# A change to a kernel

A Trainium2 kernel in Tile for eight cores. Each change is traced through the code before it is run; then its result is given, and at the end why.

## The inputs

From the reference program:

~~~python
kernel_name = 'mk_xattn_ffn_d2_seqx_r8_1b7051'
~~~

The reference program's inputs, by name, type and shape, before any split over the cores:

~~~text
x: bfloat16 [4, 512, 128]
ctx_1024: bfloat16 [4, 32, 128]
L0_xattn_Wq: bfloat16 [128, 128]
L0_xattn_bq: bfloat16 [128]
L0_xattn_Wk: bfloat16 [128, 128]
L0_xattn_bk: bfloat16 [128]
L0_xattn_Wv: bfloat16 [128, 128]
L0_xattn_bv: bfloat16 [128]
L0_xattn_Wo: bfloat16 [128, 128]
L0_xattn_bo: bfloat16 [128]
L0_ffn_We: bfloat16 [8, 128, 128]
L0_ffn_be: bfloat16 [8, 128]
L0_ffn_Wg: bfloat16 [128, 8]
L0_ffn_bg: bfloat16 [8]
L1_xattn_conv_w: bfloat16 [4, 128, 128]
L1_xattn_conv_b: bfloat16 [128]
L1_ffn_w_router: bfloat16 [8, 128]
L1_ffn_w1: bfloat16 [8, 128, 176]
L1_ffn_w2: bfloat16 [8, 176, 128]
L1_ffn_w3: bfloat16 [8, 128, 176]
~~~

## The kernel

This version passes the check below.

~~~python
import numpy as np
import concourse.bass as bass
from concourse import mybir
from concourse.libnrt import PhysicalAddress, get_dma_mask_from_physical, logical_to_physical_core_id
BF = mybir.dt.bfloat16
F32 = mybir.dt.float32
HF = mybir.dt.float16
ALU = mybir.AluOpType
ACTF = mybir.ActivationFunctionType
AX = mybir.AxisListType
EPS = 1e-5
STR = [1, 2, 4, 5, 6, 8, 9]
def input_shard_spec():
    return {
        "x": (("core_a", "core_b"), "hbm", None),
        "ctx_1024": (("core_a", "core_b"), None, None),
    }
def _tables():
    p = np.arange(128)
    eye = np.eye(128, dtype=np.float32)
    h = np.arange(16)
    mk = ((p[:, None] // 8) == h[None, :]).astype(np.float32)
    mv = (h[None, None, :] == 4 * np.arange(4)[None, :, None] + (p[:, None, None] // 32)).astype(np.float32)
    ob = np.repeat(mv, 8, axis=2).reshape(128, 512)
    base = np.concatenate([eye, mk, ob], axis=1)
    ns = -((np.arange(512)[None, :] // 32) == h[:, None]).astype(np.float32)
    lo = np.zeros((128, 14), np.float32)
    for i, c in enumerate(STR):
        e = (128 * c) // 176
        lo[:, i] = (128 * c + p) < 176 * (e + 1)
        lo[:, 7 + i] = 1 - lo[:, i]
    tau = 4 * (p % 32) + p // 32
    par = []
    for pid in range(8):
        hh = pid % 2
        s = 8 if hh == 0 else 32
        sa = (p[:, None] == p[None, :] + s).astype(np.float32)
        sb = (p[:, None] == p[None, :] + s - 128).astype(np.float32)
        e2 = np.zeros((128, 128), np.float32)
        e1 = np.zeros((128, 128), np.float32)
        if hh == 1:
            e2[np.arange(32), 96 + np.arange(32)] = 1.0
        else:
            e1[np.arange(8), 120 + np.arange(8)] = 1.0
        par.append(np.concatenate([sa, sb, e2, e1, lo, eye[:, tau]], axis=1))
    return base.astype(np.float16), ns.astype(np.float16), np.stack(par).astype(np.float16)
def kernel(tc, ins, outs):
    nc = tc.nc
    out = outs[0]
    base_np, ns_np, par_np = _tables()
    base_d = nc.inline_tensor(base_np, name="cbase")
    ns_d = nc.inline_tensor(ns_np, name="cnsel")
    par_d = nc.inline_tensor(par_np, name="cpar")
    V, S, T, G = nc.vector, nc.scalar, nc.tensor, nc.gpsimd
    with (
        tc.sbuf_pool(name="cst", bufs=1) as cp,
        tc.psum_pool(name="psa", bufs=4) as psa,
        tc.psum_pool(name="psb", bufs=3) as psb,
        tc.psum_pool(name="psf", bufs=1) as psf,
        tc.manual_schedule(engines={mybir.EngineType.Activation, mybir.EngineType.DVE, mybir.EngineType.PE}),
    ):
        def bankA(j, name, shape, dt=F32):
            return psa.tile(shape, dt, name=f"{name}{j}", tag="A")
        def bankB(j, name, shape, dt=F32):
            return psb.tile(shape, dt, name=f"{name}{j}", tag="B")
        warm = psf.tile([128, 512], F32, name="warm")
        def fill(cols):
            while cols > 0:
                n = min(cols, 512)
                T.matmul(warm[:, 0:n], lhsT=zt[:, 0:128], rhs=zt[:, 0:n], start=True, stop=True)
                cols -= n
        def sb(name, shape, dt=HF):
            return cp.tile(shape, dt, name=name)
        S.preload_act_table_set("natural_log_exp_and_others")
        def ld(name, shape, src, dt=BF, eng=nc.sync):
            t = cp.tile(shape, dt, name=name)
            eng.dma_start(out=t[:], in_=src)
            return t
        xin = ld("xin", [128, 2, 128], ins["x"].rearrange("b (j p) d -> p (b j) d", p=128))
        base = ld("base", [128, 656], base_d[:, :], HF)
        eye = base[:, 0:128]
        mk = base[:, 128:144]
        ob = base[:, 144:656].rearrange("p (g c) -> p g c", g=4)
        ctx = ld("ctx", [32, 128], ins["ctx_1024"].rearrange("b k d -> (b k) d"))
        wk_ = ld("Wk", [128, 128], ins["L0_xattn_Wk"][:, :])
        wq_ = ld("Wq", [128, 128], ins["L0_xattn_Wq"][:, :])
        nsel_t = ld("nsel", [16, 512], ns_d[:, :], HF)
        nsel = nsel_t[:].rearrange("p (g c) -> p g c", g=4)
        wv_ = ld("Wv", [128, 128], ins["L0_xattn_Wv"][:, :])
        wo_ = ld("Wo", [128, 128], ins["L0_xattn_Wo"][:, :])
        wg = ld("Wg", [128, 8], ins["L0_ffn_Wg"][:, :])
        we = ld("We", [128, 8, 128], ins["L0_ffn_We"].rearrange("e d o -> d e o"))
        cw = ld("cw", [128, 4, 128], ins["L1_xattn_conv_w"].rearrange("k d o -> d k o"))
        wr8 = ld("wr8", [8, 128], ins["L1_ffn_w_router"][:, :])
        w1 = ld("w1", [128, 8, 176], ins["L1_ffn_w1"].rearrange("e d h -> d e h"))
        w3 = ld("w3", [128, 8, 176], ins["L1_ffn_w3"].rearrange("e d h -> d e h"))
        w2 = ld("w2", [128, 11, 128], ins["L1_ffn_w2"].rearrange("e h d -> (e h) d").rearrange("(c p) d -> p c d", p=128))
        w1f = w1[:].rearrange("p e h -> p (e h)")
        w3f = w3[:].rearrange("p e h -> p (e h)")
        def ldrow(name, n, src):
            return ld(name, [1, n], src, eng=nc.gpsimd)
        bk = ldrow("bk", 128, ins["L0_xattn_bk"].rearrange("(o d) -> o d", o=1))
        bq = ldrow("bq", 128, ins["L0_xattn_bq"].rearrange("(o d) -> o d", o=1))
        bv = ldrow("bv", 128, ins["L0_xattn_bv"].rearrange("(o d) -> o d", o=1))
        bo = ldrow("bo", 128, ins["L0_xattn_bo"].rearrange("(o d) -> o d", o=1))
        be = ld("be", [8, 128], ins["L0_ffn_be"][:, :], eng=nc.gpsimd)
        bg = ldrow("bg", 8, ins["L0_ffn_bg"].rearrange("(o d) -> o d", o=1))
        cb = ldrow("cb", 128, ins["L1_xattn_conv_b"].rearrange("(o d) -> o d", o=1))
        pid = nc.gpsimd.partition_id()
        par = sb("par", [128, 654])
        nc.gpsimd.dma_start(out=par[:], in_=par_d[bass.ds(pid, 1), :, :].rearrange("a p c -> p (a c)"))
        sha = par[:, 0:128]
        shb = par[:, 128:256]
        e2 = par[0:32, 256:384]
        e1 = par[0:8, 384:512]
        eyeq = par[:, 526:654]
        ptid = nc.tensor.partition_id()
        zt = sb("zt", [128, 512], BF)
        V.memset(zt[:], 0.0)
        fill(1664)
        ones = sb("ones", [1, 128])
        V.memset(ones[:], 1.0)
        epst = sb("epst", [128, 1], F32)
        V.memset(epst[:], EPS)
        mhalf = sb("mhalf", [128, 1], F32)
        V.memset(mhalf[:], -0.5)
        recv = sb("recv", [8, 9, 128])
        V.memset(recv[:, 8, :], 0.0)
        def ln_stats(src, nm):
            st = sb(nm + "st", [128, 6], F32)
            V.bn_stats(out=st[:], in_=src)
            mvt = sb(nm + "mv", [128, 2], F32)
            V.bn_aggr(out=mvt[:], in_=st[:])
            return mvt
        def ln_rstd(mvt, nm, pool=False):
            rs = sb(nm + "rs", [128, 1], F32)
            if pool:
                G.tensor_tensor(out=rs[:], in0=mvt[:, 1:2], in1=epst[:], op=ALU.add)
                G.tensor_tensor(out=rs[:], in0=rs[:], in1=mhalf[:], op=ALU.pow)
                return rs
            lv = sb(nm + "lv", [128, 1], F32)
            S.activation(lv[:], mvt[:, 1:2], ACTF.Ln, bias=epst[:, 0:1])
            S.activation(rs[:], lv[:], ACTF.Exp, scale=-0.5)
            return rs
        def ln_apply(src, mvt, rs, nm, eng=V):
            xn = sb(nm + "xn", [128, 128])
            eng.tensor_scalar(out=xn[:], in0=src, scalar1=mvt[:, 0:1], scalar2=rs[:, 0:1], op0=ALU.subtract, op1=ALU.mult)
            return xn
        def transp(j, xn, nm, eng=V):
            pt = bankB(j, nm + "pt", [128, 128], HF)
            T.transpose(pt[:], xn[:], eye)
            t = sb(nm + "T", [128, 128])
            if eng is V:
                V.tensor_copy(t[:], pt[:])
            else:
                S.copy(t[:], pt[:])
            return t
        def kv_setup():
            ctp = bankB(0, "ctp", [128, 4, 32])
            T.matmul(ctp[:], lhsT=ctx[:], rhs=eye[0:32, 0:32].unsqueeze(1).to_broadcast([32, 4, 32]), start=True, stop=True)
            yield
            ctxT = sb("ctxT", [128, 128])
            V.tensor_copy(ctxT[:], ctp[:].rearrange("p a k -> p (a k)"))
            kp = bankB(1, "kp", [128, 32])
            T.matmul(kp[:], lhsT=wk_[:], rhs=ctxT[:, 0:32], start=True, stop=False)
            T.matmul(kp[:], lhsT=bk[:], rhs=ones[:, 0:32], start=False, stop=True)
            yield
            kf = sb("kf", [128, 16, 32])
            V.tensor_tensor(out=kf[:], in0=kp[:].unsqueeze(1).to_broadcast([128, 16, 32]),
                            in1=mk.unsqueeze(2).to_broadcast([128, 16, 32]), op=ALU.mult)
            W["kf"] = kf
            yield
            vp = bankB(1, "vp", [128, 128])
            T.matmul(vp[:], lhsT=ctxT[:], rhs=wv_[:], start=True, stop=False)
            T.matmul(vp[:], lhsT=ones[:], rhs=bv[:], start=False, stop=True)
            yield
            vb = sb("vb", [128, 4, 128])
            V.tensor_tensor(out=vb[:], in0=vp[:].unsqueeze(1).to_broadcast([128, 4, 128]), in1=ob, op=ALU.mult)
            W["vb"] = vb
            yield
        W = {}
        x2 = [None, None]
        ln3 = [None, None]
        def weighted(j, nm, yb, w):
            ya = sb(f"{nm}ya{j}", [128, 4, 128])
            yc = [sb(f"{nm}yc{j}{i}", [128, 2, 128]) for i in range(2)]
            for e in range(4):
                S.activation(ya[:, e, :], yb[0][:, e, :], ACTF.Copy, scale=w[:, e:e + 1])
            for i in range(2):
                V.tensor_tensor(out=yc[i][:], in0=yb[1][:, 2 * i:2 * i + 2, :], in1=w[:, 4 + 2 * i:6 + 2 * i].unsqueeze(2).to_broadcast([128, 2, 128]), op=ALU.mult)
            return [ya[:, 0, :], ya[:, 1, :], yc[0][:, 0, :], yc[0][:, 1, :], ya[:, 2, :], yc[1][:, 0, :], yc[1][:, 1, :], ya[:, 3, :]]
        def accum(acc, parts, last):
            for i, r in enumerate(parts):
                T.matmul(acc[:], lhsT=eye, rhs=r, start=(i == 0), stop=False)
            T.matmul(acc[:], lhsT=last[0][:], rhs=last[1][:], start=False, stop=True)
        def layer0(j):
            xj = xin[:, j, :]
            mvt = ln_stats(xj, f"a{j}")
            yield
            rs = ln_rstd(mvt, f"a{j}")
            xn = ln_apply(xj, mvt, rs, f"a{j}")
            yield
            xnT = transp(j, xn, f"a{j}", V if j == 0 else S)
            yield
            qp = bankB(j, "qp", [128, 128])
            T.matmul(qp[:], lhsT=bq[:], rhs=ones[:], start=True, stop=False)
            T.matmul(qp[:], lhsT=wq_[:], rhs=xnT[:], start=False, stop=True)
            qT = sb(f"qT{j}", [128, 128])
            S.copy(qT[:], qp[:])
            yield
            kf = W["kf"]
            sp = bankA(j, "sp", [128, 16, 32])
            T.matmul(sp[:].rearrange("p h k -> p (h k)"), lhsT=qT[:], rhs=kf[:].rearrange("p h k -> p (h k)"), start=True, stop=True)
            m = sb(f"m{j}", [128, 16])
            V.tensor_reduce(out=m[:], in_=sp[:], axis=AX.X, op=ALU.max)
            yield
            stp = bankA(j, "stp", [128, 4, 128])
            for g in range(4):
                T.matmul(stp[:, g, :], lhsT=kf[:, 4 * g:4 * g + 4, :].rearrange("p h k -> p (h k)"), rhs=qT[:], start=(g == 0), stop=False)
            yield
            mtp = bankB(j, "mtp", [16, 128], HF)
            T.transpose(mtp[:], m[:], eye)
            mT = sb(f"mT{j}", [16, 128])
            V.tensor_copy(mT[:], mtp[:])
            yield
            for g in range(4):
                T.matmul(stp[:, g, :], lhsT=nsel[:, g, :], rhs=mT[:], start=False, stop=(g == 3))
            pT = sb(f"pT{j}", [128, 4, 128])
            S.activation(pT[:], stp[:], ACTF.Exp, scale=float(1.0 / np.sqrt(8.0)))
            yield
            nd = bankA(j, "nd", [128, 128])
            for g in range(4):
                T.matmul(nd[:], lhsT=ob[:, g, :], rhs=pT[:, g, :], start=(g == 0), stop=(g == 3))
            rl = sb(f"rl{j}", [128, 128], F32)
            S.activation(rl[:], nd[:], ACTF.Ln)
            rd = sb(f"rd{j}", [128, 128], F32)
            S.activation(rd[:], rl[:], ACTF.Exp, scale=-1.0)
            yield
            num = bankB(j, "num", [128, 128])
            for g in range(4):
                T.matmul(num[:], lhsT=W["vb"][:, g, :], rhs=pT[:, g, :], start=(g == 0), stop=(g == 3))
            yield
            ap = bankB(j, "ap", [128, 128])
            T.matmul(ap[:], lhsT=ones[:], rhs=bo[:], start=True, stop=False)
            oT = sb(f"oT{j}", [128, 128])
            V.tensor_tensor(out=oT[:], in0=num[:], in1=rd[:], op=ALU.mult)
            T.matmul(ap[:], lhsT=oT[:], rhs=wo_[:], start=False, stop=True)
            yield
            x1 = sb(f"x1{j}", [128, 128], F32)
            V.tensor_tensor(out=x1[:], in0=ap[:], in1=xj, op=ALU.add)
            mvt = ln_stats(x1[:], f"b{j}")
            yield
            rs = ln_rstd(mvt, f"b{j}")
            xn2 = ln_apply(x1[:], mvt, rs, f"b{j}")
            yield
            lp = bankB(j, "lp", [128, 8])
            T.matmul(lp[:], lhsT=ones[:], rhs=bg[:], start=True, stop=False)
            xn2T = transp(j, xn2, f"b{j}", S if j == 0 else V)
            yield
            T.matmul(lp[:], lhsT=xn2T[:], rhs=wg[:], start=False, stop=True)
            mx = sb(f"mx{j}", [128, 8], F32)
            V.max(mx[:], lp[:])
            nl = sb(f"nl{j}", [128, 1], F32)
            V.tensor_scalar(out=nl[:], in0=mx[:, 0:1], scalar1=-1.0, scalar2=None, op0=ALU.mult)
            ex = sb(f"ex{j}", [128, 8], F32)
            S.activation(ex[:], lp[:], ACTF.Exp, bias=nl[:, 0:1])
            yield
            yb = [bankA(j, f"y{hb}", [128, 4, 128]) for hb in range(2)]
            for hb in range(2):
                T.matmul(yb[hb][:], lhsT=xn2T[:], rhs=we[:, 4 * hb:4 * hb + 4, :], start=True, stop=True)
            yield
            w = sb(f"gw{j}", [128, 8], F32)
            sm = sb(f"sm{j}", [128, 1], F32)
            V.scalar_tensor_tensor(out=w[:], in0=lp[:], scalar=mx[:, 1:2], in1=ex[:], op0=ALU.is_ge, op1=ALU.mult, accum_out=sm[:])
            w16 = sb(f"w16{j}", [128, 8])
            G.tensor_copy(w16[:], w[:])
            rsm = sb(f"rsm{j}", [128, 1], F32)
            V.reciprocal(rsm[:], sm[:])
            yield
            evac = weighted(j, "a", yb, w)
            yield
            wtp = bankB(j, "wtp", [8, 128])
            T.matmul(wtp[:], lhsT=w16[:], rhs=eye, start=True, stop=True)
            wT = sb(f"wT{j}", [8, 128])
            V.tensor_copy(wT[:], wtp[:])
            yield
            yp = bankB(j, "yp", [128, 128])
            accum(yp, evac, last=(wT, be))
            yield
            x2j = sb(f"x2{j}", [128, 128], F32)
            V.scalar_tensor_tensor(out=x2j[:], in0=yp[:], scalar=rsm[:, 0:1], in1=x1[:], op0=ALU.mult, op1=ALU.add)
            x2[j] = x2j
            mvt = ln_stats(x2j[:], f"c{j}")
            yield
            rs = ln_rstd(mvt, f"c{j}")
            ln3[j] = ln_apply(x2j[:], mvt, rs, f"c{j}")
            yield
        def interleave(*gens):
            gens = list(gens)
            while gens:
                for g in list(gens):
                    try:
                        next(g)
                        fill(FILL)
                    except StopIteration:
                        gens.remove(g)
        G0, G1, GK = layer0(0), layer0(1), kv_setup()
        wr = sb("wr", [128, 8])
        c3T = sb("c3T", [128, 8, 4])
        def router():
            wrp = bankB(1, "wrp", [128, 8])
            T.matmul(wrp[:], lhsT=wr8[:], rhs=eye[0:8, 0:8], start=True, stop=True)
            S.copy(wr[:], wrp[:])
        def conv1():
            c3p = bankB(0, "c3p", [128, 32], HF)
            T.transpose(c3p[:], ln3[0][0:32, :], eye[0:32, 0:32])
            S.copy(c3T[:].rearrange("p r k -> p (r k)"), c3p[:])
        def steps(seq):
            for t in seq.split():
                if t == "0":
                    next(G0)
                elif t == "1":
                    next(G1)
                elif t == "k":
                    next(GK)
                elif t == "r":
                    router()
                elif t == "c":
                    conv1()
                else:
                    fill(int(t))
        steps("0 1 k 800 k 0 1")
        steps("0 k 1 320 0 k 128")
        steps("0 1 256 0 0 k 128 1 0 1 384 r 1")
        steps("0 1 0 384 0 128 1 1 0 256 1")
        steps("0 640 0 512 1 384 0 0 256 1 0 1 256 1 0 1 1 0 0 1 384 0 1 1")
        steps("512 0 c 512 1 640 1")
        w2x = sb("w2x", [128, 14, 128], BF)
        mlo = sb("mlo", [128, 14], F32)
        G.tensor_copy(mlo[:], par[:, 512:526])
        for i, c in enumerate(STR):
            for k in (0, 7):
                G.tensor_scalar(out=w2x[:, i + k, :], in0=w2[:, c, :], scalar1=mlo[:, i + k:i + k + 1], scalar2=None, op0=ALU.mult)
        cvp = bankB(0, "cvp", [8, 128])
        T.matmul(cvp[:], lhsT=ones[:, 0:8], rhs=cb[:], start=True, stop=False)
        for k in range(4):
            T.matmul(cvp[:], lhsT=c3T[:, :, k], rhs=cw[:, k, :], start=False, stop=(k == 3))
        comp = sb("comp", [8, 128])
        S.copy(comp[:], cvp[:])
        rcv = recv[:, 0:8, :]
        with tc.collective(replica_groups=[list(range(8))], shared_outs=[rcv], sems=1) as cc:
            inc = cc.remote_dma_broadcast_einops(rcv, comp[:], remote_sem=cc.sems[0], repeat="R p f -> S p R f")
            cc.wait_inc(cc.sems[0], inc, acquire=[rcv])
        mine = [sb(f"mine{j}", [128, 128], BF) for j in (0, 1)]
        every = [sb(f"every{k}", [32, n, 512], BF) for k, n in enumerate((8, 4, 4))]
        for k in range(3):
            G.memset(every[k][:].rearrange("p r f -> p (r f)").bitcast(F32), 0.0)
        ces = [(c, e) for e in range(8) for c in range(11) if 176 * e < 128 * (c + 1) and 176 * (e + 1) > 128 * c]
        class L1:
            def __init__(t, j):
                t.j = j
            def x3_(t):
                j = t.j
                shp = bankB(j, "shp", [128, 128])
                T.matmul(shp[:], lhsT=sha, rhs=ln3[j][:], start=True, stop=False)
                if j == 0:
                    T.matmul(shp[:], lhsT=shb, rhs=ln3[1][:], start=False, stop=True)
                else:
                    T.matmul(shp[:], lhsT=e2, rhs=ctx[:], start=False, stop=False)
                    T.matmul(shp[:], lhsT=e1, rhs=recv[:, bass.ds(ptid + 1, 1), :].rearrange("p a d -> p (a d)"), start=False, stop=True)
                t.x3 = sb(f"x3{j}", [128, 128], F32)
                V.tensor_tensor(out=t.x3[:], in0=shp[:], in1=x2[j][:], op=ALU.add)
            def bn(t):
                t.stt = sb(f"d{t.j}st", [128, 6], F32)
                V.bn_stats(out=t.stt[:], in_=t.x3[:])
            def ag(t):
                j = t.j
                t.mv = sb(f"d{j}mv", [128, 2], F32)
                V.bn_aggr(out=t.mv[:], in_=t.stt[:])
                t.rs = ln_rstd(t.mv, f"d{j}", pool=(j == 1))
                if j == 0:
                    S.preload_act_table_set("silu_and_others")
            def xn(t):
                t.xn4 = ln_apply(t.x3[:], t.mv, t.rs, f"d{t.j}", V if t.j == 0 else G)
            def xt(t):
                t.xT = transp(t.j, t.xn4, f"d{t.j}", V if t.j == 0 else S)
            def lg(t):
                t.lp = bankB(t.j, "l4p", [128, 8])
                T.matmul(t.lp[:], lhsT=t.xT[:], rhs=wr[:], start=True, stop=True)
            def gate1(t):
                j = t.j
                t.mx = sb(f"mx4{j}", [128, 8], F32)
                V.max(t.mx[:], t.lp[:])
                t.df = sb(f"df4{j}", [128, 8], F32)
                V.tensor_scalar(out=t.df[:], in0=t.lp[:], scalar1=t.mx[:, 0:1], scalar2=None, op0=ALU.subtract)
                t.mk = sb(f"mk4{j}", [128, 8], F32)
                V.tensor_scalar(out=t.mk[:], in0=t.lp[:], scalar1=t.mx[:, 1:2], scalar2=None, op0=ALU.is_ge)
                t.th = sb(f"th4{j}", [128, 8], F32)
                S.activation(t.th[:], t.df[:], ACTF.Tanh, scale=0.5)
            def gate2(t):
                j = t.j
                t.dn = sb(f"dn4{j}", [128, 8], F32)
                G.tensor_scalar(out=t.dn[:], in0=t.th[:], scalar1=-1.0, scalar2=1.0, op0=ALU.mult, op1=ALU.add)
                t.up = sb(f"up4{j}", [128, 8], F32)
                G.tensor_scalar(out=t.up[:], in0=t.th[:], scalar1=1.0, scalar2=None, op0=ALU.add)
            def gate2r(t):
                V.reciprocal(t.dn[:], t.dn[:])
            def gate3(t):
                j = t.j
                t.ex = sb(f"ex4{j}", [128, 8], F32)
                t.sm = sb(f"sm4{j}", [128, 1], F32)
                V.scalar_tensor_tensor(out=t.ex[:], in0=t.up[:], scalar=1.0, in1=t.dn[:], op0=ALU.mult, op1=ALU.mult, accum_out=t.sm[:])
                t.wu = sb(f"gu4{j}", [128, 8], F32)
                G.tensor_tensor(out=t.wu[:], in0=t.mk[:], in1=t.ex[:], op=ALU.mult)
            def gate3r(t):
                t.rsm = sb(f"rsm4{t.j}", [128, 1], F32)
                V.reciprocal(t.rsm[:], t.sm[:])
                t.w = sb(f"gw4{t.j}", [128, 8], F32)
                G.tensor_scalar(out=t.w[:], in0=t.wu[:], scalar1=t.rsm[:, 0:1], scalar2=None, op0=ALU.mult)
            def x3c(t):
                t.x3h = sb(f"x3h{t.j}", [128, 128])
                (G if t.j == 0 else V).tensor_copy(t.x3h[:], t.x3[:])
            def h(t, gi):
                a, b = GR[gi]
                if gi == 0:
                    t.sl = [sb(f"sl{t.j}{g}", [128, 4, 128], BF) for g in range(3)]
                    t.vv = [sb(f"vv{t.j}{g}", [128, 4, 128], BF) for g in range(3)]
                    t.hb = {}
                h1 = bankA(t.j, f"h1_{a}_", [128, 4, 128])
                for c in range(a, b):
                    T.matmul(h1[:, c - a, :], lhsT=w1f[:, 128 * c:128 * c + 128], rhs=t.xT[:], start=True, stop=True)
                h3 = bankA(t.j, f"h3_{a}_", [128, 4, 128])
                for c in range(a, b):
                    T.matmul(h3[:, c - a, :], lhsT=w3f[:, 128 * c:128 * c + 128], rhs=t.xT[:], start=True, stop=True)
                t.hb[gi] = (h1, h3)
            def silu(t, gi):
                a, b = GR[gi]
                S.activation(t.sl[gi][:, 0:b - a, :], t.hb[gi][0][:, 0:b - a, :], ACTF.Silu)
            def mul(t, gi):
                a, b = GR[gi]
                V.tensor_tensor(out=t.vv[gi][:, 0:b - a, :], in0=t.hb[gi][1][:, 0:b - a, :], in1=t.sl[gi][:, 0:b - a, :], op=ALU.mult)
            def z(t, e0, e1_):
                if e0 == 0:
                    t.yb = [None, None]
                for e in range(e0, e1_):
                    if e % 4 == 0:
                        t.yb[e // 4] = bankB(t.j, f"z{e // 4}_", [128, 4, 128])
                    cs = [c for (c, ee) in ces if ee == e]
                    for i, c in enumerate(cs):
                        if c not in STR:
                            r = w2[:, c, :]
                        else:
                            lo = (128 * c) // 176 == e
                            r = w2x[:, STR.index(c) + (0 if lo else 7), :]
                        T.matmul(t.yb[e // 4][:, e % 4, :], lhsT=t.vv[c // 4][:, c % 4, :], rhs=r, start=(i == 0), stop=(i == len(cs) - 1))
            def evA(t, e0):
                if e0 == 0:
                    t.ya = [sb(f"bya{t.j}{i}", [128, 2, 128]) for i in range(2)]
                for e in (e0, e0 + 1):
                    S.activation(t.ya[e // 2][:, e % 2, :], t.yb[0][:, e, :], ACTF.Copy, scale=t.w[:, e:e + 1])
            def evD(t):
                t.yc = [sb(f"byc{t.j}{i}", [128, 2, 128]) for i in range(2)]
                for i in range(2):
                    V.tensor_tensor(out=t.yc[i][:], in0=t.yb[1][:, 2 * i:2 * i + 2, :], in1=t.w[:, 4 + 2 * i:6 + 2 * i].unsqueeze(2).to_broadcast([128, 2, 128]), op=ALU.mult)
            def acc(t):
                parts = [q[i][:, k, :] for i in range(2) for q in (t.ya, t.yc) for k in range(2)]
                parts = [t.x3h[:]] + parts
                t.op = bankA(t.j, "op", [128, 128])
                for n, r in enumerate(parts):
                    T.matmul(t.op[:], lhsT=eyeq, rhs=r, start=(n == 0), stop=(n == 8))
            def fin(t):
                V.tensor_copy(mine[t.j][:], t.op[:])
        GR = [(0, 4), (4, 8), (8, 11)]
        t0, t1 = L1(0), L1(1)
        t0.x3_()
        t0.x3c()
        t0.bn()
        t0.ag()
        fill(512)
        t1.x3_()
        t0.xn()
        fill(896)
        t1.bn()
        t0.xt()
        t1.ag()
        fill(256)
        t0.lg()
        t0.h(0)
        t0.silu(0)
        t0.h(1)
        t1.xn()
        t0.silu(1)
        t0.gate1()
        t1.x3c()
        t0.mul(0)
        t0.gate2()
        t1.xt()
        t0.h(2)
        t0.mul(1)
        t0.gate2r()
        t1.lg()
        t0.silu(2)
        t0.gate3()
        t1.h(0)
        t0.mul(2)
        t1.silu(0)
        t1.gate1()
        t1.gate2()
        t0.gate3r()
        t0.z(0, 4)
        t1.h(1)
        t1.mul(0)
        t1.gate2r()
        t1.silu(1)
        t0.z(4, 8)
        t0.evA(0)
        t1.h(2)
        t1.gate3()
        t1.mul(1)
        t1.silu(2)
        t0.evA(2)
        t1.gate3r()
        t0.evD()
        t1.mul(2)
        t1.z(0, 4)
        t0.acc()
        t1.evA(0)
        t0.fin()
        t1.z(4, 8)
        t1.evA(2)
        t1.evD()
        t1.acc()
        t1.fin()
        quads = out.rearrange("b (h j p i) d -> p (b h) j (i d)", h=2, j=2, i=4)
        with tc.collective(replica_groups=[list(range(8))], shared_outs=[e[:] for e in every], sems=3) as cc:
            for arm in tc.SwitchCoreId([mybir.EngineType.Pool], n=128):
                rank = arm.logical % 8
                phys = [logical_to_physical_core_id(arm.logical - rank + r, 0) for r in range(8)]
                masks = [get_dma_mask_from_physical(p, phys[0]) for p in phys]
                dst = PhysicalAddress.from_phys(phys[0], node_id=0)
                for j in (0, 1):
                    k = 0 if j == 0 else 1 if rank < 4 else 2
                    for i in range(4):
                        cc.remote_dma(every[k][:, rank - (0, 0, 4)[k], 128 * i:128 * i + 128], mine[j][32 * i:32 * i + 32, :],
                                      remote_sem=cc.sems[k], pid=dst.pnc, routing_id=dst.rid, dma_engine_mask=masks[rank])
                if rank == 0:
                    for k, (a, b) in enumerate(((0, 8), (0, 4), (4, 8))):
                        cc.wait_inc(cc.sems[k], 4 * sum(bin(m).count("1") for m in masks[a:b]), acquire=[every[k][:]])
        nc.sync.dma_start(out=quads[:, :, 0, :], in_=every[0][:])
        nc.sync.dma_start(out=quads[:, 0:4, 1, :], in_=every[1][:])
        nc.sync.dma_start(out=quads[:, 4:8, 1, :], in_=every[2][:])
~~~

## The check

Each version is built for the chip and then run in the instruction-level simulator with its race detector on. The run must end, and the outputs must be finite and agree with the reference within bounds. A version can fail by a data race, a semaphore race, a deadlock, NaN or inf, wrong values, a read of memory that it has not written, or a refusal by the build. The simulator fills memory that was never written with NaN and refuses most reads of bytes that still belong to an earlier tile. Tile gives a tile its slot at its first write; tiles of one tag take their slots in the order in which the code first writes them, while other ready work may be reordered; a deadlock over slots is found when the kernel is built.

## Change 1, to the kernel above

~~~diff
--- before.py
+++ after.py
@@ -359,6 +359,7 @@
         class L1:
             def __init__(t, j):
                 t.j = j
+                t.parts = [None] * 8
             def x3_(t):
                 j = t.j
                 shp = bankB(j, "shp", [128, 128])
@@ -441,10 +442,15 @@
                 V.tensor_tensor(out=t.vv[gi][:, 0:b - a, :], in0=t.hb[gi][1][:, 0:b - a, :], in1=t.sl[gi][:, 0:b - a, :], op=ALU.mult)
             def z(t, e0, e1_):
                 if e0 == 0:
-                    t.yb = [None, None]
+                    t.yb = [None] * 8
                 for e in range(e0, e1_):
                     if e % 4 == 0:
-                        t.yb[e // 4] = bankB(t.j, f"z{e // 4}_", [128, 4, 128])
+                        t.yb[e:e + 4] = [(bankB(t.j, f"z{e // 4}_", [128, 4, 128]), i) for i in range(4)]
+                    if t.j == 1 and e == 6:
+                        t.yb[6] = (bankB(1, "z6_", [128, 128]).unsqueeze(1), 0)
+                    if t.j == 1 and e == 7:
+                        t.yb[7] = (bankA(1, "z7_", [128, 128]).unsqueeze(1), 0)
+                    yb, i0 = t.yb[e]
                     cs = [c for (c, ee) in ces if ee == e]
                     for i, c in enumerate(cs):
                         if c not in STR:
@@ -452,19 +458,29 @@
                         else:
                             lo = (128 * c) // 176 == e
                             r = w2x[:, STR.index(c) + (0 if lo else 7), :]
-                        T.matmul(t.yb[e // 4][:, e % 4, :], lhsT=t.vv[c // 4][:, c % 4, :], rhs=r, start=(i == 0), stop=(i == len(cs) - 1))
-            def evA(t, e0):
-                if e0 == 0:
-                    t.ya = [sb(f"bya{t.j}{i}", [128, 2, 128]) for i in range(2)]
-                for e in (e0, e0 + 1):
-                    S.activation(t.ya[e // 2][:, e % 2, :], t.yb[0][:, e, :], ACTF.Copy, scale=t.w[:, e:e + 1])
-            def evD(t):
-                t.yc = [sb(f"byc{t.j}{i}", [128, 2, 128]) for i in range(2)]
-                for i in range(2):
-                    V.tensor_tensor(out=t.yc[i][:], in0=t.yb[1][:, 2 * i:2 * i + 2, :], in1=t.w[:, 4 + 2 * i:6 + 2 * i].unsqueeze(2).to_broadcast([128, 2, 128]), op=ALU.mult)
+                        T.matmul(yb[:, i0, :], lhsT=t.vv[c // 4][:, c % 4, :], rhs=r, start=(i == 0), stop=(i == len(cs) - 1))
+            def ev1(t, e):
+                y = sb(f"bya{t.j}{e}", [128, 128])
+                yb, i = t.yb[e]
+                return y, yb[:, i, :], t.w[:, e:e + 1]
+            def evA(t, e0, n=2):
+                for e in range(e0, e0 + n):
+                    y, z_, w_ = t.ev1(e)
+                    S.activation(y[:], z_, ACTF.Copy, scale=w_)
+                    t.parts[e] = y[:]
+            def evD(t, e0, n=2):
+                if n == 1:
+                    y, z_, w_ = t.ev1(e0)
+                    V.tensor_scalar(out=y[:], in0=z_, scalar1=w_, scalar2=None, op0=ALU.mult)
+                    t.parts[e0] = y[:]
+                    return
+                yb, i = t.yb[e0]
+                y = sb(f"byc{t.j}{e0}", [128, 2, 128])
+                V.tensor_tensor(out=y[:], in0=yb[:, i:i + 2, :], in1=t.w[:, e0:e0 + 2].unsqueeze(2).to_broadcast([128, 2, 128]), op=ALU.mult)
+                t.parts[e0] = y[:, 0, :]
+                t.parts[e0 + 1] = y[:, 1, :]
             def acc(t):
-                parts = [q[i][:, k, :] for i in range(2) for q in (t.ya, t.yc) for k in range(2)]
-                parts = [t.x3h[:]] + parts
+                parts = [t.x3h[:]] + [t.parts[e] for e in ((0, 1, 4, 5, 2, 3, 6, 7) if t.j == 0 else range(8))]
                 t.op = bankA(t.j, "op", [128, 128])
                 for n, r in enumerate(parts):
                     T.matmul(t.op[:], lhsT=eyeq, rhs=r, start=(n == 0), stop=(n == 8))
@@ -520,7 +536,8 @@
         t1.silu(2)
         t0.evA(2)
         t1.gate3r()
-        t0.evD()
+        t0.evD(4)
+        t0.evD(6)
         t1.mul(2)
         t1.z(0, 4)
         t0.acc()
@@ -528,7 +545,9 @@
         t0.fin()
         t1.z(4, 8)
         t1.evA(2)
-        t1.evD()
+        t1.evD(4)
+        t1.evA(7, 1)
+        t1.evD(6, 1)
         t1.acc()
         t1.fin()
         quads = out.rearrange("b (h j p i) d -> p (b h) j (i d)", h=2, j=2, i=4)
~~~

### Trace

1. Hunks in the diff's order.
 - `__init__`: adds the list `t.parts`, eight entries.
 - `z`, top: `t.yb` becomes eight entries. At e = 0 and e = 4 a list comprehension fills four entries with `(bankB(...), i)`, PSUM tag "B" (3 slots). For `t.j == 1`, entry 6 gets a tag B tile and entry 7 a tag A tile (4 slots), both [128, 128] with `.unsqueeze(1)`.
 - `z`, matmul: the output becomes `yb[:, i0, :]`.
 - `ev1`, `evA`, `evD`: new SBUF tiles `bya{j}{e}` [128, 128] and `byc{j}{e0}` [128, 2, 128], fp16, filled into `t.parts`.
 - `acc`: reads `t.parts` in a chosen order.
 - Calls: `t0.evD(4)`, `t0.evD(6)`; `t1.evD(4)`, `t1.evA(7, 1)`, `t1.evD(6, 1)`.
 No semaphore is touched.

2. `t.parts` coverage. For t0: `evA(0)` fills 0, 1; `evA(2)` fills 2, 3; `evD(4)` fills 4, 5; `evD(6)` fills 6, 7. For t1: 0, 1, 2, 3, then 4, 5, then 7, then 6. All eight are set before `acc`, which makes nine parts with `x3h`, so `stop=(n == 8)` still falls on the last. The sum does not depend on which order the experts come in, beyond rounding. This closes.

3. SBUF names. `bya00` to `bya03`, `byc04`, `byc06`; `bya10` to `bya13`, `byc14`, `bya17`, `bya16`. All are distinct, and the bytes are close to the old total: each expert still has 256 bytes per partition.

4. Operands of the new instructions. `V.tensor_scalar(out=y[:], in0=z_, scalar1=w_, ...)` has one PSUM fp32 input, an fp32 [128, 1] pointer scalar in SBUF and an fp16 SBUF output. VectorE may read PSUM, and the restriction on a narrow output in PSUM does not touch this fp16 output in SBUF. Legal.

5. How many banks does the comprehension make? The line is `t.yb[e:e + 4] = [(bankB(t.j, f"z{e // 4}_", [128, 4, 128]), i) for i in range(4)]`. The element expression is evaluated on every trip, so `bankB` runs for i = 0, 1, 2 and 3. Each call reaches `psb.tile(shape, dt, name=..., tag="B")`, and gives a new tile of 128*4*4 = 2048 bytes per partition, one full bank. The removed line made one tile for four experts. Now entries 0 to 3 hold four different tiles Z0, Z1, Z2, Z3, and expert e is written only at index e % 4 of its own tile.

6. Run `t0.z(0, 4)` by hand. Tag B has `bufs=3`.
 - e = 0: `yb, i0 = t.yb[0]` is (Z0, 0). The first matmul into `yb[:, 0, :]` is Z0's first write, and takes a slot.
 - e = 1: (Z1, 1), a second slot.
 - e = 2: (Z2, 2), a third slot. The earlier B tiles must be free by then. The last are `d0pt`, `l4p0`, `d1pt`, `l4p1`; the last reads of `l4p1` are in `t1.gate1()`, which is coded before, so they can be.
 - e = 3: (Z3, 3), a fourth tile of the tag. It needs Z0, Z1 or Z2 released.

7. Who releases Z0? Its only reader is `S.activation(y[:], z_, ACTF.Copy, scale=w_)` for e = 0 in `t0.evA(0)`. Z1 is read for e = 1 in the same call and Z2 in `t0.evA(2)`. The calls stand in this order: `t0.z(0, 4)`, `t1.h(1)`, `t1.mul(0)`, `t1.gate2r()`, `t1.silu(1)`, `t0.z(4, 8)`, `t0.evA(0)`.

8. Can the Activation engine reach `evA(0)` while TensorE stands at Z3? The kernel opens `tc.manual_schedule(engines={... Activation, ... DVE, ... PE})`, which by its name and arguments holds these three engines to code order. On Activation, `t1.silu(1)` comes before `t0.evA(0)`. It reads `t.hb[1][0]`, the h1 bank written by `t1.h(1)`. On TensorE `t1.h(1)` comes after `t0.z(0, 4)`, whose e = 3 matmul waits for a slot. The chain is: Z3's first write waits for Z0's release; that waits for `evA(0)`; that stands behind `t1.silu(1)`; that waits for `t1.h(1)`; that stands behind Z3's write. The cycle is closed, and no timing opens it.

9. Could another slot be freed instead? Only three slots exist, and they hold Z0, Z1 and Z2, whose readers are all in `evA`. Keeping an older B tile alive would only make matters worse. `t0.z(4, 8)` adds four more tiles in front of `evA(0)`, so eight live tiles would be asked of three slots.

10. If the Activation order were free, would the rest hold? `t0.evD(4)` takes `yb, i = t.yb[4]`, which is (Z4, 0), and reads `yb[:, 0:2, :]`. Only index 0 of Z4 is written; expert 5 is at index 1 of Z5. `evD(6)` reads Z6 at 2:4, where index 3 was never written. So a read of unwritten or foreign PSUM bytes lies behind the deadlock. `evA` alone would be sound, since it uses each entry's own tile and index.

11. t1's overrides. Entry 6 becomes a tag B tile and entry 7 a tag A tile. For A, the writes before it are h1 and h3 of group 2 and t0's `op`; their readers, `silu`, `mul` and `fin`, are coded so that a slot frees without waiting on later work. `.unsqueeze(1)` is called on the tile rather than on `tile[:]`, as the other places do; the printed lines do not show whether a tile has that method, so no finding rests on it.

12. Accumulation flags. The Trainium skill's PSUM page says that a `first_mm` matmul clears the written-bits of its whole bank in the quadrants it writes. Each expert's group ends before the next begins, so no open group is cut. This closes.

13. Weighing. The certain fault met first is that of steps 6 to 8: four tag B tiles must be live at once with three slots, while TensorE and Activation keep code order. A deadlock over slots is found when the kernel is built, before any simulated read could meet step 10's unwritten bytes. The forecast is a deadlock; the main doubt is whether the builder objects earlier to `.unsqueeze` on a tile.

Verdict before the run: it deadlocks (chance of passing: 3 in 100).

### Result

The version deadlocked.

~~~text
concourse.bass_interp.DeadlockException: Deadlock detected!
Tile z0_0_656 (needed by I-664, InstMatmult from kernel.py::461) is waiting for a slot of tag 'B' of pool 'psb' (bufs=3); all of that tag's slots are held by z0_0_653, z0_0_654, z0_0_655.
If the tiles on a line above must be live at the same time, raise bufs= for their tag or give some of them another tag.
Core 0, ins I-665, InstMatmult from kernel.py::461 deadlocked waiting for instruction I-664, InstMatmult from kernel.py::461 to start in instruction I-665
Core 0, ins I-667, InstMatmult from kernel.py::432 deadlocked waiting for instruction I-665, InstMatmult from kernel.py::461 to start in instruction I-667
Core 0, ins I-668, InstMatmult from kernel.py::432 deadlocked waiting for instruction I-667, InstMatmult from kernel.py::432 to start in instruction I-668
Core 0, ins I-669, InstMatmult from kernel.py::432 deadlocked waiting for instruction I-667, InstMatmult from kernel.py::432 to start in instruction I-669
Core 0, ins I-672, InstMatmult from kernel.py::435 deadlocked waiting for instruction I-667, InstMatmult from kernel.py::432 to start in instruction I-672
Core 0, ins I-672, InstMatmult from kernel.py::435 deadlocked waiting for instruction I-670, InstMatmult from kernels/tile_own_c
~~~

## Trying a fix

Steps 5 to 8 found this fault. The message's z0_0_653, z0_0_654 and z0_0_655 are Z0 to Z2 in the three `psb` slots of tag 'B', and z0_0_656, wanted by I-664, is Z3. One tile per four experts is required.

~~~diff
--- before.py
+++ after.py
@@ -446,5 +446,6 @@
                 for e in range(e0, e1_):
                     if e % 4 == 0:
-                        t.yb[e:e + 4] = [(bankB(t.j, f"z{e // 4}_", [128, 4, 128]), i) for i in range(4)]
+                        zb = bankB(t.j, f"z{e // 4}_", [128, 4, 128])
+                        t.yb[e:e + 4] = [(zb, i) for i in range(4)]
                     if t.j == 1 and e == 6:
                         t.yb[6] = (bankB(1, "z6_", [128, 128]).unsqueeze(1), 0)
~~~

Four experts again share one bank, and `evD` reads a tile whose two indices are both written. The extra tiles remain: `z6_` follows the two t0 banks, t1's `z0_` and `z1_`, and can take the slot freed by `t0.evD(6)`; `z7_` can take one freed by `t1.silu(1)` or `t1.mul(1)`. Neither release stands behind its taker. The small remaining risk is `.unsqueeze` on a tile. Chance of passing: 93 in 100.

The patched version passed the check.

The run confirms that the shared bank cures the fault and that `.unsqueeze(1)` works on a tile; the patched version was not run on a chip. The split stays whole and nothing is given up. "One tile per four experts is required" and "Four experts again share one bank" are too wide: for `t.j == 1`, experts 6 and 7 have banks of their own. No other place needs mending.

## Why change 1 failed

A tag has only `bufs` slots, as the message shows, and a tile takes one at its first write, as the check's text says. The tile keeps its slot until every instruction that uses it is done. Before the change one `bankB` call served each group of four experts, so `t0.z(0, 4)` took one slot of the tag and had no need to wait for `t0.evA(0)`.

On a chip. The build stops while the instructions are being ordered, so no program exists and nothing reaches a chip.

The trace in hindsight. Steps 5 to 8 decided it, and they hold. Step 8 took code order from the name and arguments of `tc.manual_schedule`; the message shows waits of that kind between matmuls, and for Activation it remains likely.

The doubt of steps 11 and 13 over `.unsqueeze(1)` on a tile is settled by the pass, since the patched version keeps both calls.

Step 10's second fault, reads of unwritten indices by `evD(4)` and `evD(6)`, was never reached in a run. The patched version does not have it: experts 4 to 7 of `t0` share one bank, and experts 4 and 5 of `t1` share another.

To carry over. When an allocation moves into a comprehension, count how often the call runs and compare the tiles live at once with the tag's `bufs`. Then follow the first release through each engine's code order to see whether it stands behind the write that waits.
